# A change to a kernel

A Trainium2 kernel in raw Bass. Each change is traced through the code before it is run; then its result is given, and at the end why.

## The inputs

From the reference program:

~~~python
kernel_name = 'mk_vit_tower_d1_tok_img2048_r4_cd74d9'
~~~

The reference program's inputs, by name, type and shape:

~~~text
x: float32 [16, 256, 64, 2]
L0_tok_log_dt: float32 [256]
L0_tok_B_ri: float32 [256, 64, 2]
L0_tok_inv_A_real: float32 [256, 64]
L0_tok_A_imag: float32 [256, 64]
L0_attn_w_qkv: float32 [512, 1536]
L0_attn_b_qkv: float32 [1536]
L0_attn_pool_q: float32 [4, 512]
L0_attn_w_lm_qkv: float32 [512, 1536]
L0_attn_b_lm_qkv: float32 [1536]
L0_attn_w_lm_out: float32 [512, 512]
L0_attn_b_lm_out: float32 [512]
L0_attn_w_l2t_q: float32 [512, 512]
L0_attn_b_l2t_q: float32 [512]
L0_attn_w_l2t_out: float32 [512, 512]
L0_attn_b_l2t_out: float32 [512]
L0_attn_w_lm_kv: float32 [512, 1024]
L0_attn_b_lm_kv: float32 [1024]
L0_attn_w_out: float32 [512, 512]
L0_attn_b_out: float32 [512]
L0_attn_w_gate: float32 [512, 32]
L0_attn_b_gate: float32 [32]
L0_ffn_w_gate: float32 [2048, 512]
L0_ffn_w_up: float32 [2048, 512]
L0_ffn_w_down: float32 [512, 2048]
~~~

## The kernel

This version passes the check below. Parts that the changes do not touch are left out, as marked.

~~~python
import math
from contextlib import ExitStack, contextmanager
import concourse.bass as bass
import numpy as np
from concourse import mybir
ALU = mybir.AluOpType
ACT = mybir.ActivationFunctionType
AX = mybir.AxisListType
F32 = mybir.dt.float32
BF16 = mybir.dt.bfloat16
FP8 = mybir.dt.float8e4
U32 = mybir.dt.uint32
P = 128
BATCH = 16
TOK = 256
D = 512
NST = 64
H = 32
DH = 16
# ... lines 20 to 24 left out
I = 2048
KC = D // P
QB = 32
# ... lines 28 to 31 left out
ROUND = 1.5 * 2.0 ** 23
# ... lines 33 to 42 left out
def shape_constants():
# ... lines 44 to 46 left out
    inv = (np.float32(1.0) / np.float32(10000.0) ** (np.arange(0, DH, 2, dtype=np.float32) / np.float32(DH)))
# ... lines 48 to 68 left out
class Steps:
    def __init__(self, eng, sem, per=0, turn=None):
        self.eng, self.sem, self.per, self.turn, self.n = eng, sem, per, turn, 0
    def mark(self, ins):
        ins.then_inc(self.sem, 1)
        self.n += 1
        return self.n
    def wait(self, n):
        self.eng.wait_ge(self.sem, n if self.turn is None else self.turn * self.per + n)
    def __call__(self, ins):
        self.wait(self.mark(ins))
    def end(self):
        assert self.n == self.per, f"steps per turn: {self.n}"
class PerTile:
    def __init__(self, sem, per=1):
        self.sem, self.per = sem, per
    def credit(self, eng):
        eng.sem_inc(self.sem, 2 * self.per)
    def upto(self, t, j=None):
        return t * self.per + (2 * self.per + (self.per if j is None else j))
    def done(self, t, back):
        return t * self.per + (3 - back) * self.per
def tokenizer(nc, A, consts_d, h_d):
    CH = 8
    NCH = TOK // CH
    ctx = ExitStack()
    with ctx:
        def sb(name, shape, dt=F32):
            return ctx.enter_context(nc.sbuf_tensor(name, shape, dt))
        def sem(name):
            return nc.alloc_semaphore(name)
# ... lines 100 to 118 left out
        ps = [ctx.enter_context(nc.psum_tensor(f"tk_ps{i}", [P, 512], F32)) for i in range(8)]
# ... lines 120 to 125 left out
        ident = c("ident")
# ... lines 127 to 150 left out
        block = ctx.enter_context(nc.Block())
# ... lines 152 to 213 left out
        def _(pool):
# ... lines 215 to 217 left out
            for ri in range(2):
                for a in range(2):
                    src = xin[:, a].rearrange("p c (n r) -> p c n r", r=2)[:, :, :, ri]
# ... lines 221 to 382 left out
def three_parts(nc, dve, st, row, parts, tmp):
    st(dve.tensor_copy(parts[0:1, 0], row))
    st(dve.tensor_tensor(tmp, row, parts[0:1, 0], ALU.subtract))
    st(dve.tensor_copy(parts[0:1, 1], tmp))
    st(dve.tensor_tensor(tmp, tmp, parts[0:1, 1], ALU.subtract))
    st(dve.tensor_copy(parts[0:1, 2], tmp))
class PoolAttention:
    def __init__(self, nc, ctx, name):
        def sb(n, shape, dt=F32):
            return ctx.enter_context(nc.sbuf_tensor(f"{name}_{n}", shape, dt))
        def count(n, per=1):
            return PerTile(nc.alloc_semaphore(f"{name}_{n}"), per)
# ... lines 395 to 398 left out
        self.pT = sb("pT", [P, 2, P])
        self.lmx = sb("lmx", [P, KC, 2, 8, M])
        self.zeroed = nc.alloc_semaphore(f"{name}_zeroed")
# ... lines 402 to 431 left out
    def tensor_transpose(self, pe, t, bank, ident):
        pe.wait_ge(self.prob.sem, self.prob.upto(t))
        pe.transpose(bank[:, P:2 * P], self.pa[:].rearrange("p b s -> p (b s)"), ident).then_inc(self.ptp.sem, 1)
# ... lines 435 to 446 left out
    def vector_pick(self, dve, t, bank, headm, out):
        dve.wait_ge(self.sums.sem, self.sums.upto(t))
        dve.wait_ge(self.lm.sem, self.lm.done(t, 1))
        dve.tensor_tensor(self.lmx[:].rearrange("p c b h m -> p (c b) h m"),
                          bank[:, 0:256].rearrange("p (c h m) -> p c h m", c=8, h=8),
                          headm[:, None, :, None].to_broadcast([P, 8, 8, M]), ALU.mult).then_inc(self.read.sem, 1)
# ... lines 453 to 456 left out
def attention_local(nc, A, K, h_s, q_s, k_s, v_s, o_s):
    ctx = ExitStack()
    with ctx:
        def sb(name, shape, dt=F32):
            return ctx.enter_context(nc.sbuf_tensor("al_" + name, shape, dt))
        def sem(name):
            return nc.alloc_semaphore("al_" + name)
        def count(name, per=1):
            return PerTile(sem(name), per)
        c = K.c
# ... lines 467 to 474 stand in the diff
        pq = sb("pq", [P, KC, M])
        pqs = sb("pqs", [P, KC, 8, M])
        kpar = sb("kpar", [P, 2])
# ... lines 478 to 487 left out
        r1 = sb("r1", [P, 2 * H, DH])
        r2 = sb("r2", [P, 2 * H, DH])
        qk = sb("qk", [P, 2 * D])
        tg = sb("tg", [P, H])
        omg = sb("omg", [P, 2, H])
        v = sb("v", [P, 2, D])
        vbd = sb("vbd", [P, 2, 2, 4, KC, 2, DH + 1])
        qT = sb("qT", [P, 2, KC, P])
        kT = sb("kT", [P, 2, KC, P])
# ... lines 497 to 506 stand in the diff
        s_b3 = sem("s_b3")
        s_set = sem("s_set")
        s_pset = sem("s_pset")
        hx_in = [count(f"hx_in{u}", 16) for u in range(2)]
        xn_r, xt_p, xT_r, gate_p, qkv_p, rope_r, qk_r, v_r, tg_r = (count(n) for n in (
            "xnc", "xtp", "xTc", "gatep", "qkvp", "rope", "qkc", "vc", "tgc"))
        qT_p, qT_r, kT_p, kT_r, kbd_r, pv_p, o_r = (count(n) for n in (
            "qTp", "qTc", "kTp", "kTc", "kbdc", "pvp", "oc"))
        s_p = count("sp", 4)
        sub_r = count("sub", 4)
        exp_r = count("exp", 4)
        pt_p = count("ptp", 4)
        pt_a = count("pta", 2)
        pt_d = count("ptd", 2)
        v_out, qk_out, o_out = ([count(f"{n}_out{T}", per) for T in range(2)] for n, per in (
            ("v", 16), ("qk", 32), ("o", 16)))
# ... lines 523 to 529 stand in the diff
        def _(sp):
            sp.dma_start(w[:], A["L0_attn_w_qkv"].rearrange("(c p) n -> p c n", p=P)).then_inc(s_w, 16)
            sp.dma_start(wg[:], A["L0_attn_w_gate"].rearrange("(c p) n -> p c n", p=P)).then_inc(s_w, 16)
            sp.dma_start(b_row[:, 0:3 * D], A["L0_attn_b_qkv"].rearrange("(a n) -> a n", a=1)).then_inc(s_wl, 16)
            sp.dma_start(b_row[:, 3 * D:], A["L0_attn_b_gate"].rearrange("(a n) -> a n", a=1)).then_inc(s_wl, 16)
            for cc in range(KC):
                sp.dma_start(pq[:, cc], A["L0_attn_pool_q"][:, cc * P:(cc + 1) * P].rearrange("m p -> p m")
                             ).then_inc(s_wl, 16)
            for q in (*hx_in, *v_out, *qk_out, *o_out):
# ... lines 539 to 544 stand in the diff
            with sp.Fori(0, BATCH) as i:
                for T in range(2):
                    sp.wait_ge(xn_r.sem, xn_r.upto(i * 2 + T))
                    sp.dma_start(hx[:, T], h_s[bass.ds((i + 1) % BATCH, 1), T * P:(T + 1) * P].rearrange(
                        "a p d -> (a p) d")).then_inc(hx_in[T].sem, 16)
                for T in range(2):
                    t = i * 2 + T
                    row = lambda x: x[bass.ds(t, 1)].rearrange("a p d -> (a p) d")
                    sp.wait_ge(v_r.sem, v_r.upto(t))
                    sp.dma_start(row(v_s), v[:, T]).then_inc(v_out[T].sem, 16)
                    sp.wait_ge(qT_r.sem, qT_r.upto(t))
                    sp.dma_start(row(q_s), qT[:, T].rearrange("p c t -> p (c t)")).then_inc(qk_out[T].sem, 16)
                    sp.wait_ge(kT_r.sem, kT_r.upto(t))
# ... lines 558 to 567 stand in the diff
            pool.memset(att.pT[:], 0.0).then_inc(att.zeroed, 1)
            qk_r.credit(pool)
            def rope_sum(t):
                pool.wait_ge(rope_r.sem, rope_r.upto(t))
# ... lines 572 to 584 stand in the diff
            act.wait_ge(att.zeroed, 1)
            def x_and_gate(t):
                act.wait_ge(xt_p.sem, xt_p.upto(t))
                act.activation(xT[:].rearrange("p c t -> p (c t)"), ps[:, 6], ACT.Copy).then_inc(xT_r.sem, 1)
                act.wait_ge(gate_p.sem, gate_p.upto(t))
                act.wait_ge(rope_r.sem, rope_r.done(t, 1))
                act.activation(tg[:], ps[:, 6, 0:H], ACT.Tanh, scale=0.5).then_inc(tg_r.sem, 1)
            def values(t, i, T):
                act.wait_ge(qkv_p.sem, qkv_p.upto(t))
                act.wait_ge(v_out[T].sem, v_out[T].done(i, 1))
                act.activation(v[:, T], ps[:, 6], ACT.Copy)
# ... lines 596 to 599 left out
                ins.then_inc(v_r.sem, 1)
            x_and_gate(0)
            values(0, 0, 0)
            with act.Fori(0, BATCH) as i:
                for T in range(2):
                    t = i * 2 + T
                    act.wait_ge(qT_p.sem, qT_p.upto(t))
                    act.wait_ge(qk_out[T].sem, qk_out[T].done(i, 1))
                    act.activation(qT[:, T].rearrange("p c t -> p (c t)"), ps[:, 4], ACT.Copy).then_inc(qT_r.sem, 1)
                    act.wait_ge(kT_p.sem, kT_p.upto(t))
                    act.activation(kT[:, T].rearrange("p c t -> p (c t)"), ps[:, 5], ACT.Copy).then_inc(kT_r.sem, 1)
                    att.scalar_exp(act, t, ps[:, 7])
                    x_and_gate(t + 1)
                    for g in range(4):
                        act.wait_ge(sub_r.sem, sub_r.upto(t, g + 1))
                        act.activation(p[:, g], p[:, g], ACT.Exp).then_inc(exp_r.sem, 1)
                    att.scalar_copy(act, t, ps[:, 7])
                    for g in (0, 2):
# ... lines 618 to 623 stand in the diff
            dve.memset(ones3[:], 1.0).then_inc(s_set, 1)
            dve.wait_ge(s_pset, 1)
            for T in range(2):
                dve.memset(vbd[0:S, T, :, :, :, 0, DH:DH + 1], 1.0)
# ... lines 628 to 634 stand in the diff
                                 c("headm")[:, None, :, None].to_broadcast([P, KC, 8, M]), ALU.mult))
            st(dve.tensor_scalar(pqs[:], pqs[:], SCALE, None, ALU.mult))
            dve.sem_inc(s_b3, 1)
            for q in (xn_r, rope_r, kbd_r, sub_r, pt_d, o_r):
                q.credit(dve)
            att.credits(None, None, dve)
            def norm(i, ls):
                for T in range(2):
                    dve.wait_ge(hx_in[T].sem, hx_in[T].upto(i))
                    ls.mark(dve.bn_stats(bn[:, T], hx[:, T]))
                ls.wait(ls.n)
                dve.sem_inc(s_tick, 1)
# ... lines 647 to 650 left out
                for T in range(2):
                    dve.wait_ge(xt_p.sem, xt_p.done(i * 2 + T, 2))
                    dve.tensor_scalar(xn[:, T], hx[:, T], y1[:, T:T + 1], nmr[:, T:T + 1], ALU.mult, ALU.add
                                      ).then_inc(xn_r.sem, 1)
            def rope(t, i, T):
                dve.wait_ge(tg_r.sem, tg_r.upto(t))
                dve.wait_ge(o_out[T].sem, o_out[T].done(i, 1))
                dve.tensor_scalar(omg[:, T], tg[:], -0.5, 0.5, ALU.mult, ALU.add)
                dve.tensor_scalar(o[:, T, D:], tg[:], 0.5, 0.5, ALU.mult, ALU.add)
                dve.wait_ge(qkv_p.sem, qkv_p.upto(t))
# ... lines 661 to 663 left out
                rs = c("rope_s")[:, T * DH:(T + 1) * DH]
                dve.tensor_tensor(r1[:], x, rc[:, None, :].to_broadcast([P, 2 * H, DH]), ALU.mult)
                for e in range(2):
# ... lines 667 to 676 stand in the diff
                    dve.wait_ge(s_p.sem, s_p.done(t, 1))
                    for r in range(2):
                        ins = dve.tensor_scalar(kbd[:, :, :, r].rearrange("p c b s -> p (c b) s"),
# ... lines 680 to 683 left out
                    dve.wait_ge(s_p.sem, s_p.upto(t))
                    ls(dve.tensor_reduce(mx[:], ps[:, 0:4].rearrange("p b (h s) -> p (b h) s", s=S), AX.X, ALU.max))
                    dve.wait_ge(pt_p.sem, pt_p.done(t, 1))
                    for g in range(4):
                        dve.tensor_tensor(p[:, g].rearrange("p (h s) -> p h s", s=S),
                                          ps[:, g].rearrange("p (h s) -> p h s", s=S),
                                          mx[:, 8 * g:8 * g + 8, None].to_broadcast([P, 8, S]), ALU.subtract
                                          ).then_inc(sub_r.sem, 1)
# ... lines 692 to 697 stand in the diff
                        dve.tensor_copy(pT[:, g], ps[:, g]).then_inc(pt_d.sem, 1)
                    att.vector_pick(dve, t, ps[:, 7, 256:], c("headm"), lambda b: K.lmfT[
                        :, :, bass.ds(i * NL + (2 * T + b) * M, M)])
                    dve.wait_ge(pv_p.sem, pv_p.upto(t))
                    pv = ps[:, 0:2, 0:272].rearrange("p b (k r d) -> p b k r d", k=8, r=2)
                    for b in range(2):
                        ls.mark(dve.reciprocal(rden[:, 16 * b:16 * b + 16].rearrange("p (k r) -> p k r", r=2),
                                               pv[:, b, :, :, DH]))
                    ls.wait(ls.n)
# ... lines 707 to 709 left out
                    for g in range(4):
                        k0 = 4 * (g % 2)
                        ins = dve.tensor_tensor(
                            o[:, T, 0:D].rearrange("p (c g r d) -> p g c r d", c=KC, g=4, r=2)[:, g],
                            pv[:, g // 2, k0:k0 + 4, :, 0:DH],
                            rg[:, 8 * g:8 * g + 8].rearrange("p (c r) -> p c r", r=2)[:, :, :, None]
                            .to_broadcast([P, KC, 2, DH]), ALU.mult)
                    ins.then_inc(o_r.sem, 1)
# ... lines 718 to 724 stand in the diff
            pe.wait_ge(s_set, 2)
            pe.wait_ge(s_dset, 9)
            def project(t, T):
                pe.wait_ge(xn_r.sem, xn_r.upto(t))
                pe.wait_ge(v_r.sem, v_r.done(t, 1))
                for k in range(KC):
                    ins = pe.transpose(ps[:, 6, k * P:(k + 1) * P], xn[:, T, k * P:(k + 1) * P], ident)
                ins.then_inc(xt_p.sem, 1)
                pe.wait_ge(xT_r.sem, xT_r.upto(t))
                for out, n, rhs, first in ((ps[:, 6, 0:H], 3, wg, None), (ps[:, 4], 0, w, qT_r), (ps[:, 5], 1, w, kT_r),
                                           (ps[:, 6], 2, w, tg_r)):
# ... lines 736 to 744 left out
                    if n == 3:
                        ins.then_inc(gate_p.sem, 1)
                ins.then_inc(qkv_p.sem, 1)
            project(0, 0)
            with pe.Fori(0, BATCH) as i:
                for T in range(2):
                    t = i * 2 + T
                    pe.wait_ge(qk_r.sem, qk_r.upto(t))
                    for k in range(KC):
                        ins = pe.transpose(ps[:, 4, k * P:(k + 1) * P], qk[:, k * P:(k + 1) * P], ident)
                    ins.then_inc(qT_p.sem, 1)
                    for k in range(KC):
                        ins = pe.transpose(ps[:, 5, k * P:(k + 1) * P], qk[:, D + k * P:D + (k + 1) * P], ident)
                    ins.then_inc(kT_p.sem, 1)
                    pe.wait_ge(kT_r.sem, kT_r.upto(t))
                    pe.wait_ge(att.read.sem, att.read.done(t, 1))
                    for k in range(KC):
                        ins = pe.matmul(ps[32 * k:32 * k + 32, 7, 0:P], pqs[:, k].rearrange("p h m -> p (h m)"),
                                        kT[:, T, k], start=True, stop=True)
                    ins.then_inc(att.scores.sem, 1)
# ... lines 765 to 770 stand in the diff
                    pe.wait_ge(qT_r.sem, qT_r.upto(t))
                    pe.wait_ge(kbd_r.sem, kbd_r.upto(t))
                    for k in range(KC):
                        for b in range(2):
                            for g in range(4):
                                rows = slice(32 * g, 32 * g + 32)
                                ins = pe.matmul(ps[b * S:(b + 1) * S, g, k * P:(k + 1) * P],
                                                qT[rows, T, k, b * S:(b + 1) * S],
                                                kbd[rows, k, b].rearrange("p r s -> p (r s)"),
                                                start=False, stop=True, skip_group_check=True)
                    ins.then_inc(s_p.sem, 4)
                    project(t + 1, 1 - T)
                    att.tensor_transpose(pe, t, ps[:, 7], ident)
                    for g in range(4):
                        pe.wait_ge(exp_r.sem, exp_r.upto(t, g + 1))
                        for k in range(KC):
                            ins = pe.transpose(ps[:, g, k * P:(k + 1) * P], p[:, g, k * P:(k + 1) * P], ident)
                        ins.then_inc(pt_p.sem, 1)
                    att.tensor_sums(pe, t, ps[:, 7, 256:], v[:, T])
                    for g in range(4):
                        if g == 0:
                            pe.wait_ge(pt_a.sem, pt_a.upto(t, 1))
                            pe.wait_ge(pt_d.sem, pt_d.upto(t, 1))
                        elif g == 2:
                            pe.wait_ge(pt_a.sem, pt_a.upto(t, 2))
                        elif g == 3:
                            pe.wait_ge(pt_d.sem, pt_d.upto(t, 2))
                        for k in range(KC):
                            for b in range(2):
                                kk = 4 * (g % 2) + k
                                ins = pe.matmul(ps[b * S:(b + 1) * S, g // 2, 34 * kk:34 * kk + 34],
                                                pT[:, g, k * P + b * S:k * P + (b + 1) * S],
# ... lines 803 to 808 stand in the diff
        def sb(name, shape, dt=F32):
            return ctx.enter_context(nc.sbuf_tensor("la_" + name, shape, dt))
        def sem(name):
            return nc.alloc_semaphore("la_" + name)
        c = K.c
        ident = c("ident")
        w, wo, wq = sb("w", [P, KC, 3 * D]), sb("wo", [P, KC, D]), sb("wq", [P, KC, D])
# ... lines 816 to 823 left out
        pT = sb("pT", [P, 2, 4, 512])
# ... lines 825 to 828 left out
        ps = ctx.enter_context(nc.psum_tensor("la_ps", [P, 8, 512], F32))
        s_w, s_w2 = sem("w_in"), sem("w2_in")
# ... lines 831 to 833 left out
        s_lot, s_lotc, s_op, s_lm, s_qp, s_q = (sem(n) for n in ("lot", "lotc", "op", "lm", "qp", "qc"))
        block = ctx.enter_context(nc.Block())
        @block.sync
        def _(sp):
            sp.dma_start(w[:], A["L0_attn_w_lm_qkv"].rearrange("(c p) n -> p c n", p=P)).then_inc(s_w, 16)
            sp.dma_start(bqk[:], A["L0_attn_b_lm_qkv"][0:2 * D].rearrange("(c p) -> p c", p=P)).then_inc(s_w, 16)
            sp.dma_start(bv[:], A["L0_attn_b_lm_qkv"][2 * D:].partition_broadcast(P)).then_inc(s_w, 16)
            sp.dma_start(wo[:], A["L0_attn_w_lm_out"].rearrange("(c p) n -> p c n", p=P)).then_inc(s_w2, 16)
            sp.dma_start(bo[:], A["L0_attn_b_lm_out"].rearrange("(c p) -> p c", p=P)).then_inc(s_w2, 16)
            sp.dma_start(wq[:], A["L0_attn_w_l2t_q"].rearrange("(c p) n -> p c n", p=P)).then_inc(s_w2, 16)
            sp.dma_start(bq[:], A["L0_attn_b_l2t_q"].rearrange("(c p) -> p c", p=P)).then_inc(s_w2, 16)
        @block.scalar
        def _(act):
            act.wait_ge(s_w, 48)
            for m in range(2 * KC):
                act.wait_ge(s_qk_p, m + 1)
                act.activation(qkT[:, m], ps[:, m, 0:ROWS], ACT.Identity, bias=bqk[:, m:m + 1]).then_inc(s_qk, 1)
            for n in range(4):
                for g in range(4):
                    act.wait_ge(s_sub, 4 * n + g + 1)
                    act.activation(p[:, n % 2, g], p[:, n % 2, g], ACT.Exp).then_inc(s_exp, 1)
                for g in (0, 2):
                    act.wait_ge(s_pt, 4 * n + g + 1)
                    act.activation(pT[:, n % 2, g], ps[:, 4 * (n % 2) + g], ACT.Copy).then_inc(s_pta, 1)
            for R in range(2):
                act.wait_ge(s_lot, R + 1)
                act.activation(loT[:, :, R * P:(R + 1) * P], ps[:, R].rearrange("p (c t) -> p c t", c=KC), ACT.Copy
                               ).then_inc(s_lotc, 1)
        @block.vector
        def _(dve):
            dve.tensor_scalar(kpar[:], c("par"), SCALE, None, ALU.mult).then_inc(s_set, 1)
            dve.tensor_copy(mask[:], c("lmask")[:, None, :].to_broadcast([P, 4, P])).then_inc(s_set, 1)
# ... lines 866 to 874 left out
            for R in range(2):
                dve.wait_ge(s_v_p, R + 1)
                dve.tensor_tensor(v[:, R, :, 0:DH], ps[:, R].rearrange("p (h d) -> p h d", d=DH),
                                  bv[:].rearrange("p (h d) -> p h d", d=DH), ALU.add).then_inc(s_v, 1)
            for n in range(4):
# ... lines 880 to 889 left out
                for g in (1, 3):
                    dve.wait_ge(s_pt, 4 * n + g + 1)
                    dve.tensor_copy(pT[:, u, g], ps[:, 4 * u + g]).then_inc(s_ptd, 1)
# ... lines 893 to 903 left out
            for m in range(KC):
                dve.wait_ge(s_op, m + 1)
                dve.scalar_tensor_tensor(K.lmfT[:, m], ps[:, 4 + m, 0:ROWS], bo[:, m:m + 1], K.lmfT[:, m],
                                         ALU.add, ALU.add).then_inc(s_lm, 1)
# ... lines 908 to 912 left out
        def _(pe):
# ... lines 914 to 928 left out
            def scores(n):
# ... lines 930 to 935 left out
                for j in range(2):
                    for g in range(4):
                        rows = slice(32 * g, 32 * g + 32)
# ... lines 939 to 980 left out
def landmarks_from_tokens(nc, K, k_s, v_s):
    ctx = ExitStack()
    with ctx:
        def sb(name, shape, dt=F32):
            return ctx.enter_context(nc.sbuf_tensor("lt_" + name, shape, dt))
        def count(name, per=1):
            return PerTile(nc.alloc_semaphore("lt_" + name), per)
# ... lines 988 to 990 left out
        ps = ctx.enter_context(nc.psum_tensor("lt_ps", [P, 8, 512], F32))
        kv_in = [count(f"kv_in{T}", 32) for T in range(2)]
        ql_r = count("qlc")
        s_d = nc.alloc_semaphore("lt_d")
        att = PoolAttention(nc, ctx, "lt")
        block = ctx.enter_context(nc.Block())
        @block.sync
        def _(sp):
            for q in kv_in:
                q.credit(sp)
            with sp.Fori(0, BATCH) as i:
                for T in range(2):
                    t = i * 2 + T
                    sp.wait_ge(att.sums.sem, att.sums.done(t, 2))
                    sp.dma_start(kT[:, T].rearrange("p c t -> p (c t)"), k_s[bass.ds(t, 1)].rearrange(
                        "a p d -> (a p) d")).then_inc(kv_in[T].sem, 16)
                    sp.dma_start(v[:, T], v_s[bass.ds(t, 1)].rearrange("a p d -> (a p) d")).then_inc(kv_in[T].sem, 16)
        @block.gpsimd
        def _(pool):
            pool.memset(att.pT[:], 0.0).then_inc(att.zeroed, 1)
        @block.scalar
        def _(act):
            att.credits(None, act, None)
            act.wait_ge(att.zeroed, 1)
            with act.Fori(0, BATCH) as i:
                for T in range(2):
                    t = i * 2 + T
                    att.scalar_exp(act, t, ps[:, 2 * T])
                    att.scalar_copy(act, t, ps[:, 2 * T])
# ... lines 1020 to 1041 left out
        def _(pe):
            att.credits(pe, None, None)
            with pe.Fori(0, BATCH) as i:
                for T in range(2):
                    t = i * 2 + T
                    pe.wait_ge(kv_in[T].sem, kv_in[T].upto(i))
                    pe.wait_ge(ql_r.sem, ql_r.upto(t))
                    pe.wait_ge(att.ptc.sem, att.ptc.done(t, 2))
                    for b in range(2):
                        for k in range(KC):
                            ins = pe.matmul(ps[32 * k:32 * k + 32, 2 * T, b * S:(b + 1) * S],
                                            ql[:, T, b, k].rearrange("p h m -> p (h m)"),
                                            kT[:, T, k, b * S:(b + 1) * S], start=True, stop=True)
                    ins.then_inc(att.scores.sem, 1)
                    att.tensor_transpose(pe, t, ps[:, 2 * T], c("ident"))
                    pe.wait_ge(att.read.sem, att.read.done(t, 2))
                    att.tensor_sums(pe, t, ps[:, 2 * T + 1], v[:, T])
def landmark_keys(nc, A, K, gv_s):
    ctx = ExitStack()
    with ctx:
        def sb(name, shape, dt=F32):
            return ctx.enter_context(nc.sbuf_tensor("lk_" + name, shape, dt))
        def sem(name):
            return nc.alloc_semaphore("lk_" + name)
# ... lines 1066 to 1068 left out
        ps = ctx.enter_context(nc.psum_tensor("lk_ps", [P, 8, 512], F32))
        s_w, s_op, s_lm, s_kp, s_vp, s_v, s_out = (sem(n) for n in ("w", "op", "lm", "kp", "vp", "v", "out"))
        block = ctx.enter_context(nc.Block())
        @block.sync
        def _(sp):
            sp.dma_start(wo[:], A["L0_attn_w_l2t_out"].rearrange("(c p) n -> p c n", p=P)).then_inc(s_w, 16)
            sp.dma_start(wkv[:], A["L0_attn_w_lm_kv"].rearrange("(c p) n -> p c n", p=P)).then_inc(s_w, 16)
            sp.dma_start(bo[:], A["L0_attn_b_l2t_out"].rearrange("(c p) -> p c", p=P)).then_inc(s_w, 16)
            sp.dma_start(bk[:], A["L0_attn_b_lm_kv"][0:D].rearrange("(c p) -> p c", p=P)).then_inc(s_w, 16)
            sp.dma_start(bv[:], A["L0_attn_b_lm_kv"][D:].partition_broadcast(P)).then_inc(s_w, 16)
            for R in range(2):
                sp.wait_ge(s_v, R + 1)
                sp.dma_start(gv_s[R * P:(R + 1) * P], gv[:, R]).then_inc(s_out, 16)
            sp.wait_ge(s_out, 32)
        @block.vector
        def _(dve):
            dve.wait_ge(s_w, 80)
            for m in range(KC):
                dve.wait_ge(s_op, m + 1)
                dve.scalar_tensor_tensor(K.lmfT[:, m], ps[:, m, 0:ROWS], bo[:, m:m + 1], K.lmfT[:, m],
                                         ALU.add, ALU.add).then_inc(s_lm, 1)
            for m in range(KC):
                dve.wait_ge(s_kp, m + 1)
                dve.tensor_scalar(K.gkT[:, m], ps[:, 4 + m, 0:ROWS], bk[:, m:m + 1], SCALE, ALU.add, ALU.mult)
            for R in range(2):
                dve.wait_ge(s_vp, R + 1)
                dve.tensor_tensor(gv[:, R], ps[:, R], bv[:], ALU.add).then_inc(s_v, 1)
# ... lines 1096 to 1114 left out
EXP_MASK = 0x7F800000
def block_exponents(eng, st, x, ebits, inv, back, inv_offset, back_offset):
    lo, hi = 3 << 23, 249 << 23
    st(eng.tensor_reduce(ebits.bitcast(F32), x, AX.X, ALU.max, apply_absolute_value=True))
    st(eng.tensor_scalar(ebits, ebits, EXP_MASK, None, ALU.bitwise_and))
# ... lines 1120 to 1196 stand in the diff
    st(dve.tensor_scalar(t.bitcast(U32), ve.bitcast(U32), 1, None, ALU.logical_shift_right))
    st(dve.tensor_scalar(y.bitcast(U32), t.bitcast(U32), -1.0, float(RSQRT_SEED), ALU.mult, ALU.add))
    for _ in range(3):
# ... lines 1200 to 1204 left out
        st(dve.tensor_scalar(t, t, -0.5, 1.5, ALU.mult, ALU.add))
        st(dve.tensor_tensor(y, y, t, ALU.mult))
def attention_global(nc, A, K, h_s, q_s, o_s, gv_s, h1_s):
    ctx = ExitStack()
    with ctx:
        def sb(name, shape, dt=F32):
            return ctx.enter_context(nc.sbuf_tensor("ag_" + name, shape, dt))
        def sem(name):
            return nc.alloc_semaphore("ag_" + name)
        def count(name, per=1):
            return PerTile(sem(name), per)
        c = K.c
        ident = c("ident")
        w = sb("w", [P, KC, D])
        b_row, b_tmp = sb("b_row", [1, D]), sb("b_tmp", [1, D])
        b_parts, b3, ones3 = sb("b_parts", [1, 3, D], BF16), sb("b3", [3, D], BF16), sb("ones3", [3, P], BF16)
# ... lines 1221 to 1226 left out
        p, pT = sb("p", [P, 2, D]), sb("pT", [P, 2, KC, P])
# ... lines 1228 to 1234 left out
        eb, inv, back = sb("eb", [P, 32], U32), sb("inv", [P, 32]), sb("back", [P, 32])
        ps = ctx.enter_context(nc.psum_tensor("ag_ps", [P, 7, 512], F32))
        psx = ctx.enter_context(nc.psum_tensor("ag_psx", [P, 8, P], BF16))
        s_w, s_wl, s_b3, s_set, s_d = (sem(n) for n in ("w_in", "wl", "b3s", "set", "d"))
# ... lines 1239 to 1242 left out
        s_p, sub_r, exp_r, sg_r, pt_p, pt_r, pv_p, a2_r, a_r, at_p, at_r = (count(n) for n in (
            "s", "sub", "exp", "sgr", "ptp", "ptr", "pv", "a2_r", "a_r", "atp", "atr"))
        h1_r, ex_r, xv_r, xq_r, xt_p, xt_r = (count(n) for n in ("h1r", "exr", "xvr", "xqr", "xtp", "xtr"))
        op_p, h1_t = count("op", 2), count("h1t", 2)
        h1_out = count("h1_out", 32)
        block = ctx.enter_context(nc.Block())
# ... lines 1249 to 1253 left out
        def _(sp):
            sp.dma_start(w[:], A["L0_attn_w_out"].rearrange("(c p) n -> p c n", p=P)).then_inc(s_w, 16)
            sp.dma_start(b_row[:], A["L0_attn_b_out"].rearrange("(a n) -> a n", a=1)).then_inc(s_wl, 16)
# ... lines 1257 to 1262 left out
            def both(x, src, q, i, cols):
                ii = element(i)
                sp.dma_start(x, src[bass.ds(ii * 2, 2), :, cols].rearrange("a p d -> p a d")).then_inc(q.sem, 16)
# ... lines 1266 to 1276 left out
            for i in range(3):
                if i:
                    sp.wait_ge(s_p.sem, s_p.upto(i - 1))
# ... lines 1280 to 1286 left out
                if i == 0:
                    sp.wait_ge(s_b3, 1)
                    for k in range(3):
                        sp.dma_start(b3[k:k + 1], b_parts[0:1, k]).then_inc(s_w, 16)
# ... lines 1291 to 1294 left out
            sp.wait_ge(s_p.sem, s_p.upto(2))
            queries(3)
            with sp.Fori(0, BATCH) as j:
# ... lines 1298 to 1302 left out
                sp.sem_inc(s_ticks, 1)
                gates(j + 3)
                sp.wait_ge(gbd_r.sem, gbd_r.upto(j + 2))
                sp.sem_inc(s_ticks, 1)
                values(j + 3)
                sp.wait_ge(s_p.sem, s_p.upto(j + 3))
# ... lines 1309 to 1354 left out
        def _(act):
# ... lines 1356 to 1364 left out
            def rows(i):
# ... lines 1366 to 1388 left out
        def _(dve):
# ... lines 1390 to 1432 left out
            blocks = lambda x: x.rearrange("p b (k s) -> p (b k) s", s=QB)
# ... lines 1434 to 1469 left out
        def _(pe):
# ... lines 1471 to 1495 left out
            def rows(i):
# ... lines 1497 to 1538 left out
def ffn(nc, K, h1_s, out):
    ctx = ExitStack()
    with ctx:
        def sb(name, shape, dt=F32):
            return ctx.enter_context(nc.sbuf_tensor("ff_" + name, shape, dt))
        def count(name, per=1):
            return PerTile(nc.alloc_semaphore("ff_" + name), per)
# ... lines 1546 to 1549 left out
        eb, inv, back = sb("eb", [P, 16], U32), sb("inv", [P, 16]), sb("back", [P, 2, 16])
        zT = sb("zT", [P, 2, KC, P], BF16)
        h1, y = sb("h1", [P, 2, D]), sb("y", [P, 2, D])
        ps = ctx.enter_context(nc.psum_tensor("ff_ps", [P, 6, 512], F32))
# ... lines 1554 to 1558 left out
        s_d = nc.alloc_semaphore("ff_d")
        s_tick, s_tickp = (nc.alloc_semaphore(f"ff_tick{k}") for k in range(2))
        block = ctx.enter_context(nc.Block())
        NP = 2 * NC
        @block.sync
        def _(sp):
            for q in (*h1_in, *y_out):
                q.credit(sp)
            with sp.Fori(0, BATCH) as i:
                for T in range(2):
                    t = i * 2 + T
                    sp.wait_ge(y_r.sem, y_r.done(t, 2))
                    sp.dma_start(h1[:, T], h1_s[bass.ds(t, 1)].rearrange("a p d -> (a p) d")
                                 ).then_inc(h1_in[T].sem, 16)
                for T in range(2):
                    sp.wait_ge(y_r.sem, y_r.upto(i * 2 + T))
                    sp.dma_start(out[bass.ds(i, 1), T * P:(T + 1) * P].rearrange("a p d -> (a p) d"), y[:, T]
                                 ).then_inc(y_out[T].sem, 16)
            for q in y_out:
                sp.wait_ge(q.sem, q.upto(BATCH - 1))
# ... lines 1579 to 1599 left out
        def _(pool):
            zq_r.credit(pool)
            with pool.Fori(0, BATCH) as i:
                for j in range(NP):
                    q, u = i * NP + j, j % 2
                    pool.wait_ge(z8_r.sem, z8_r.upto(q))
                    pool.wait_ge(zt_p.sem, zt_p.done(q, 2))
                    pool.sem_inc(s_tickp, 1)
                    pool.tensor_tensor(zq[:, u].rearrange("p (k s) -> p k s", s=QB),
                                       z8[:, u].rearrange("p (k s) -> p k s", s=QB),
                                       back[:, u, :, None].to_broadcast([P, 16, QB]), ALU.mult
                                       ).then_inc(zq_r.sem, 1)
        @block.vector
        def _(dve):
# ... lines 1614 to 1621 left out
            with dve.Fori(0, BATCH) as i:
                ls = Steps(dve, s_d, NP * 6, i)
                for j in range(NP):
# ... lines 1625 to 1633 left out
                    dve.sem_inc(s_tick, 1)
# ... lines 1635 to 1681 left out
class Kept:
    def __init__(self, nc, ctx):
        self.cst = ctx.enter_context(nc.sbuf_tensor("cst", [P, NCONST], F32))
        self.identb = ctx.enter_context(nc.sbuf_tensor("identb", [P, P], BF16))
# ... lines 1686 to 1690 left out
        self.wgT = ctx.enter_context(nc.sbuf_tensor("wgT", [P, KC, I], BF16))
        self.wuT = ctx.enter_context(nc.sbuf_tensor("wuT", [P, KC, I], BF16))
        self.wdT = ctx.enter_context(nc.sbuf_tensor("wdT", [P, I // P, D], BF16))
# ... lines 1694 to 1697 left out
def load_constants(nc, K, consts_d):
    with nc.semaphore("kc_in") as s_in, nc.semaphore("kc_set") as s_set, nc.Block() as block:
        @block.sync
        def _(sp):
            sp.dma_start(K.cst[:], consts_d).then_inc(s_in, 16)
        @block.vector
        def _(dve):
            dve.wait_ge(s_in, 16)
            dve.memset(K.eps[:], EPS_LN).then_inc(s_set, 1)
            dve.tensor_copy(K.identb[:], K.c("ident")).then_inc(s_set, 1)
@contextmanager
def phase(nc):
    before = nc.snapshot_sems()
    yield
    nc.clear_and_free_semaphores(nc.allocated_since(before))
    nc.all_engine_barrier()
def build(nc, A, consts_d, out):
    def scratch(name, shape, dt=F32):
        return nc.dram_tensor(name, shape, dt, kind="Internal").ap()
    NT = 2 * BATCH
# ... lines 1718 to 1720 left out
    with ExitStack() as ctx:
        ctx.enter_context(nc.allow_non_contiguous_dma(reason="a few thousand scalars of parameters"))
        with phase(nc):
            tokenizer(nc, A, consts_d, h_s)
        K = Kept(nc, ctx)
        load_constants(nc, K, consts_d)
        with phase(nc):
            attention_local(nc, A, K, h_s, q_s, k_s, v_s, o_s)
        with phase(nc):
            landmark_attention(nc, A, K, None)
        with phase(nc):
            landmarks_from_tokens(nc, K, k_s, v_s)
        gv_s = scratch("gv_s", (ROWS, D))
        with phase(nc):
            landmark_keys(nc, A, K, gv_s)
        h1_s = scratch("h1_s", (NT, P, D))
        with nc.sbuf_tensor("xqT", [P, KC, NT * P], BF16) as K.xqT:
# ... lines 1738 to 1745 stand in the diff
        'L0_attn_b_lm_out', 'L0_attn_w_l2t_q', 'L0_attn_b_l2t_q', 'L0_attn_w_l2t_out', 'L0_attn_b_l2t_out',
        'L0_attn_w_lm_kv', 'L0_attn_b_lm_kv', 'L0_attn_w_out', 'L0_attn_b_out', 'L0_attn_w_gate',
        'L0_attn_b_gate', 'L0_ffn_w_gate', 'L0_ffn_w_up', 'L0_ffn_w_down']
# ... lines 1749 to 1763 left out
    for i, (shape, dtype) in enumerate(_OUTS):
# ... lines 1765 to 1770 left out
~~~

## The check

Each version is built for the chip and then run in the instruction-level simulator with its race detector on. The run must end, and the outputs must be finite and agree with the reference within bounds. A version can fail by a data race, a semaphore race, a deadlock, NaN or inf, wrong values, a read of memory that it has not written, or a refusal by the build. The simulator fills memory that was never written with NaN and refuses most reads of bytes that still belong to an earlier tile.

## Change 1, to the kernel above

~~~diff
--- before.py
+++ after.py
@@ -467,8 +467,6 @@
         ident = c("ident")
         w = sb("w", [P, KC, 3 * D])
         wg = sb("wg", [P, KC, H])
-        b_row = sb("b_row", [1, 3 * D + H])
-        b_tmp = sb("b_tmp", [1, 3 * D + H])
         b_parts = sb("b_parts", [1, 3, 3 * D + H], BF16)
         b3 = sb("b3", [3, 3 * D + H], BF16)
         ones3 = sb("ones3", [3, P], BF16)
@@ -497,10 +495,13 @@
         kbd = sb("kbd", [P, KC, 2, 2, S])
         p = sb("p", [P, 4, 512])
         pT = sb("pT", [P, 4, 512])
+        b_row, b_tmp = (x[0:1].rearrange("p g n -> p (g n)")[:, 0:3 * D + H] for x in (pT, p))
         mx = sb("mx", [P, H])
         rden = sb("rden", [P, H])
         rg = sb("rg", [P, H])
         o = sb("o", [P, 2, D + H])
+        qwt, qv, qe, qq = (sb(n, [P, 3, D]) for n in ("qwt", "qv", "qe", "qq"))
+        qeb, qinv, qback = sb("qeb", [P, 48], U32), sb("qinv", [P, 48]), sb("qback", [P, 48])
         ps = ctx.enter_context(nc.psum_tensor("al_ps", [P, 8, 512], F32))
         s_w = sem("s_w")
         s_wl = sem("s_wl")
@@ -523,7 +524,20 @@
         s_d = sem("s_d")
         s_dset = sem("s_dset")
         s_tick = sem("s_tick")
+        wq_in, wx_r, wv_r, we_r = count("wq_in", 48), count("wx"), count("wv"), count("we")
+        wq_r, wt_p, wt_r = count("wq", 3), count("wtp", 3), count("wtr", 3)
+        s_pw, s_pset_w = sem("s_pw"), sem("s_pset_w")
         att = PoolAttention(nc, ctx, "ap")
+        def weight_sources(n):
+            wg_, wu_, wd_ = A["L0_ffn_w_gate"], A["L0_ffn_w_up"], A["L0_ffn_w_down"]
+            m = n % BATCH
+            return (wg_[bass.ds(m * P, P), :], wu_[bass.ds(m * P, P), :],
+                    wd_[bass.ds((m % 4) * P, P), bass.ds((m // 4) * D, D)])
+        def weight_targets(n):
+            return (K.wgT[:, :, bass.ds(n * P, P)], K.wuT[:, :, bass.ds(n * P, P)],
+                    K.wdT[:, bass.ds((n // 4) * KC, KC), bass.ds((n % 4) * P, P)])
+        blocks = lambda x: x.rearrange("p (k s) -> p k s", s=QB)
+        spread = lambda x: x[:, :, None].to_broadcast([P, 16, QB])
         pvx = ps[:, 6].rearrange("p (c g r d) -> p g c r d", c=KC, g=4, r=2)
         block = ctx.enter_context(nc.Block())
         @block.sync
@@ -539,6 +553,13 @@
                 q.credit(sp)
             for T in range(2):
                 sp.dma_start(hx[:, T], h_s[0, T * P:(T + 1) * P]).then_inc(hx_in[T].sem, 16)
+            wq_in.credit(sp)
+            def weights(n):
+                sp.wait_ge(wv_r.sem, wv_r.done(n, 1))
+                for u, x in enumerate(weight_sources(n)):
+                    sp.dma_start(qwt[:, u], x).then_inc(wq_in.sem, 16)
+            weights(0)
+            weights(1)
             sp.wait_ge(s_b3, 1)
             for k in range(3):
                 sp.dma_start(b3[k:k + 1], b_parts[0:1, k]).then_inc(s_w, 16)
@@ -558,10 +579,13 @@
                     sp.dma_start(row(k_s), kT[:, T].rearrange("p c t -> p (c t)")).then_inc(qk_out[T].sem, 16)
                     sp.wait_ge(o_r.sem, o_r.upto(t))
                     sp.dma_start(row(o_s), o[:, T]).then_inc(o_out[T].sem, 16)
+                    if T == 0:
+                        weights(i + 2)
             for q in (*v_out, *qk_out, *o_out):
                 sp.wait_ge(q.sem, q.upto(BATCH - 1))
             for q in hx_in:
                 sp.wait_ge(q.sem, q.upto(BATCH))
+            sp.wait_ge(wq_in.sem, wq_in.upto(BATCH + 1))
         @block.gpsimd
         def _(pool):
             pool.memset(vbd[:], 0.0).then_inc(s_pset, 1)
@@ -572,13 +596,37 @@
                 pool.wait_ge(kT_p.sem, kT_p.done(t, 1))
                 pool.tensor_tensor(qk[:].rearrange("p (h d) -> p h d", d=DH), r1[:], r2[:], ALU.add
                                    ).then_inc(qk_r.sem, 1)
+            def scaled(n):
+                pool.wait_ge(wx_r.sem, wx_r.upto(n))
+                for u in range(3):
+                    ins = pool.tensor_tensor(blocks(qv[:, u]), blocks(qwt[:, u]), spread(qinv[:, 16 * u:16 * u + 16]),
+                                             ALU.mult)
+                ins.then_inc(wv_r.sem, 1)
+            def rounded(n, ls):
+                pool.wait_ge(we_r.sem, we_r.upto(n))
+                for u in range(3):
+                    ls(pool.tensor_tensor(qv[:, u], qv[:, u], qe[:, u], ALU.add))
+                    ls(pool.tensor_tensor(qv[:, u], qv[:, u], qe[:, u], ALU.subtract))
+                    pool.wait_ge(wt_p.sem, wt_p.upto(n - 1, u + 1))
+                    pool.tensor_tensor(blocks(qq[:, u]), blocks(qv[:, u]), spread(qback[:, 16 * u:16 * u + 16]),
+                                       ALU.mult).then_inc(wq_r.sem, 1)
+            wv_r.credit(pool)
+            wq_r.credit(pool)
             rope_sum(0)
+            scaled(0)
+            rounded(0, Steps(pool, s_pset_w, 6))
             with pool.Fori(0, BATCH) as i:
                 for T in range(2):
                     rope_sum(i * 2 + T + 1)
+                    if T == 0:
+                        scaled(i + 1)
+                    else:
+                        ls = Steps(pool, s_pw, 6, i)
+                        rounded(i + 1, ls)
+                        ls.end()
         @block.scalar
         def _(act):
-            for q in (xT_r, v_r, tg_r, qT_r, kT_r, exp_r, pt_a):
+            for q in (xT_r, v_r, tg_r, qT_r, kT_r, exp_r, pt_a, wt_r):
                 q.credit(act)
             att.credits(None, act, None)
             act.wait_ge(s_pset, 1)
@@ -618,6 +666,10 @@
                         act.wait_ge(pt_p.sem, pt_p.upto(t, g + 1))
                         act.activation(pT[:, g], ps[:, g], ACT.Copy).then_inc(pt_a.sem, 1)
                     values(t + 1, i + T, 1 - T)
+                    for u, out in list(enumerate(weight_targets(i)))[2 * T:2 * T + 2]:
+                        act.wait_ge(wt_p.sem, wt_p.upto(i, u + 1))
+                        act.activation(out, ps[:, 2 + u % 2].rearrange("p (k r) -> p k r", k=KC), ACT.Copy
+                                       ).then_inc(wt_r.sem, 1)
         @block.vector
         def _(dve):
             st = Steps(dve, s_dset)
@@ -628,7 +680,7 @@
                 ins = dve.memset(vbd[S:P, T, :, :, :, 1, DH:DH + 1], 1.0)
             ins.then_inc(s_set, 1)
             dve.wait_ge(s_wl, 16 * 6)
-            three_parts(nc, dve, st, b_row[:], b_parts, b_tmp[:])
+            three_parts(nc, dve, st, b_row, b_parts, b_tmp)
             st.mark(dve.tensor_copy(caus[:], c("causal")[:, None, :].to_broadcast([P, 8, S])))
             st.mark(dve.tensor_scalar(kpar[:], c("par"), SCALE, None, ALU.mult))
             st(dve.tensor_tensor(pqs[:], pq[:, :, None, :].to_broadcast([P, KC, 8, M]),
@@ -667,10 +719,27 @@
                     ins = dve.tensor_tensor(r2[:, :, e::2], x[:, :, 1 - e::2],
                                             rs[:, None, e::2].to_broadcast([P, 2 * H, DH // 2]), ALU.mult)
                 ins.then_inc(rope_r.sem, 1)
+            def exponents(n, ls):
+                dve.wait_ge(wq_in.sem, wq_in.upto(n))
+                dve.wait_ge(wq_r.sem, wq_r.done(n, 1))
+                block_exponents(dve, ls, qwt[:].rearrange("p u (k s) -> p (u k) s", s=QB), qeb[:], qinv[:], qback[:],
+                                2, -2)
+                ls.wait(ls.n)
+                dve.sem_inc(wx_r.sem, 1)
+            def binades(n, ls):
+                dve.wait_ge(wv_r.sem, wv_r.upto(n))
+                ls(dve.tensor_scalar(qe[:].bitcast(U32), qv[:].bitcast(U32), EXP_MASK, None, ALU.bitwise_and))
+                ls.mark(dve.tensor_scalar(qe[:], qe[:], 1.0, ROUND / 2, ALU.max, ALU.mult))
+                ls(dve.tensor_scalar(qv[:], qv[:], 6.0, -6.0, ALU.min, ALU.max))
+                dve.sem_inc(we_r.sem, 1)
+            wx_r.credit(dve)
+            we_r.credit(dve)
             norm(0, st)
             rope(0, 0, 0)
+            exponents(0, st)
+            binades(0, st)
             with dve.Fori(0, BATCH) as i:
-                ls = Steps(dve, s_d, 30, i)
+                ls = Steps(dve, s_d, 38, i)
                 for T in range(2):
                     t = i * 2 + T
                     dve.wait_ge(kT_r.sem, kT_r.upto(t))
@@ -692,6 +761,9 @@
                     att.vector_norm(dve, t, ls)
                     if T == 0:
                         norm(i + 1, ls)
+                        exponents(i + 1, ls)
+                    else:
+                        binades(i + 1, ls)
                     rope(t + 1, i + T, 1 - T)
                     for g in (1, 3):
                         dve.wait_ge(pt_p.sem, pt_p.upto(t, g + 1))
@@ -718,7 +790,7 @@
                 ls.end()
         @block.tensor
         def _(pe):
-            for q in (xt_p, gate_p, qkv_p, qT_p, kT_p, s_p, pt_p, pv_p):
+            for q in (xt_p, gate_p, qkv_p, qT_p, kT_p, s_p, pt_p, pv_p, wt_p):
                 q.credit(pe)
             att.credits(pe, None, None)
             pe.wait_ge(s_w, 16 * 5)
@@ -765,6 +837,7 @@
                     pe.wait_ge(pt_a.sem, pt_a.done(t, 1))
                     pe.wait_ge(pt_d.sem, pt_d.done(t, 1))
                     pe.wait_ge(o_r.sem, o_r.done(t, 1))
+                    pe.wait_ge(wt_r.sem, wt_r.upto(i, 2) if T else wt_r.done(i, 1))
                     for g in range(4):
                         pe.matmul(ps[:, g], K.identb[:], caus[:].rearrange("p h s -> p (h s)"),
                                   start=True, stop=False, skip_group_check=True)
@@ -803,6 +876,11 @@
                                                 vbd[:, T, b, g, k].rearrange("p r d -> p (r d)"),
                                                 start=True, stop=True)
                     ins.then_inc(pv_p.sem, 1)
+                    for u in (range(2) if T == 0 else range(2, 3)):
+                        pe.wait_ge(wq_r.sem, wq_r.upto(i, u + 1))
+                        for k in range(KC):
+                            ins = pe.transpose(ps[:, 2 + u % 2, k * P:(k + 1) * P], qq[:, u, k * P:(k + 1) * P], ident)
+                        ins.then_inc(wt_p.sem, 1)
 def landmark_attention(nc, A, K, L):
     ctx = ExitStack()
     with ctx:
@@ -1120,77 +1198,6 @@
     st(eng.tensor_scalar(ebits, ebits, float(lo), float(hi), ALU.max, ALU.min))
     st.mark(eng.tensor_scalar(inv.bitcast(U32), ebits, -1.0, float((254 + inv_offset) << 23), ALU.mult, ALU.add))
     st(eng.tensor_scalar(back, ebits.bitcast(F32), 2.0 ** back_offset, None, ALU.mult))
-def quantize_weights(nc, A, K):
-    ctx = ExitStack()
-    UN = 12
-    NI = 4
-    with ctx:
-        def sb(name, shape, dt=F32):
-            return ctx.enter_context(nc.sbuf_tensor("qw_" + name, shape, dt))
-        def count(name, per=1):
-            return PerTile(nc.alloc_semaphore("qw_" + name), per)
-        wt = sb("wt", [P, 2, D])
-        v, e, t = sb("v", [P, D]), sb("e", [P, D]), sb("t", [P, D])
-        eb, inv, back = sb("eb", [P, 16], U32), sb("inv", [P, 16]), sb("back", [P, 16])
-        qc = sb("qc", [P, D], BF16)
-        q = sb("q", [P, 2, D], BF16)
-        ps = [ctx.enter_context(nc.psum_tensor(f"qw_ps{u}", [P, 8, P], BF16)) for u in range(2)]
-        w_in = [count(f"in{u}", 16) for u in range(2)]
-        q_r, tr_p, cp = count("q"), count("tr"), count("cp")
-        s_d = nc.alloc_semaphore("qw_d")
-        block = ctx.enter_context(nc.Block())
-        def units(i):
-            wg, wu, wd = A["L0_ffn_w_gate"], A["L0_ffn_w_up"], A["L0_ffn_w_down"]
-            for n in range(4):
-                rows = bass.ds((i * 4 + n) * P, P)
-                yield wg[rows, :], K.wgT[:, :, rows]
-                yield wu[rows, :], K.wuT[:, :, rows]
-                yield wd[bass.ds(i * P, P), n * D:(n + 1) * D], K.wdT[:, 4 * n:4 * n + 4, bass.ds(i * P, P)]
-        @block.sync
-        def _(sp):
-            for c_ in w_in:
-                c_.credit(sp)
-            with sp.Fori(0, NI) as i:
-                for n, (src, _) in enumerate(units(i)):
-                    sp.wait_ge(q_r.sem, q_r.done(i * UN + n, 2))
-                    sp.dma_start(wt[:, n % 2], src).then_inc(w_in[n % 2].sem, 16)
-        @block.scalar
-        def _(act):
-            cp.credit(act)
-            with act.Fori(0, NI) as i:
-                for n, (_, dst) in enumerate(units(i)):
-                    act.wait_ge(tr_p.sem, tr_p.upto(i * UN + n))
-                    act.activation(dst, ps[n % 2][:, 0:KC], ACT.Copy).then_inc(cp.sem, 1)
-        @block.vector
-        def _(dve):
-            q_r.credit(dve)
-            with dve.Fori(0, NI) as i:
-                st = Steps(dve, s_d, UN * 11, i)
-                for n in range(UN):
-                    u = n % 2
-                    dve.wait_ge(w_in[u].sem, w_in[u].upto(i * (UN // 2) + n // 2))
-                    b3 = lambda x: x.rearrange("p (k s) -> p k s", s=QB)
-                    spread = lambda x: x[:, :, None].to_broadcast([P, 16, QB])
-                    block_exponents(dve, st, b3(wt[:, u]), eb[:], inv[:], back[:], 2, -2)
-                    st(dve.tensor_tensor(b3(v[:]), b3(wt[:, u]), spread(inv[:]), ALU.mult))
-                    st(dve.tensor_scalar(e[:].bitcast(U32), v[:].bitcast(U32), EXP_MASK, None, ALU.bitwise_and))
-                    st(dve.tensor_scalar(e[:], e[:], 1.0, ROUND / 2, ALU.max, ALU.mult))
-                    st(dve.tensor_tensor(t[:], v[:], e[:], ALU.add))
-                    st(dve.tensor_tensor(t[:], t[:], e[:], ALU.subtract))
-                    st(dve.tensor_scalar(qc[:], t[:], 6.0, -6.0, ALU.min, ALU.max))
-                    dve.wait_ge(tr_p.sem, tr_p.done(i * UN + n, 2))
-                    dve.tensor_tensor(b3(q[:, u]), b3(qc[:]), spread(back[:]), ALU.mult).then_inc(q_r.sem, 1)
-                st.end()
-        @block.tensor
-        def _(pe):
-            tr_p.credit(pe)
-            with pe.Fori(0, NI) as i:
-                for n in range(UN):
-                    pe.wait_ge(q_r.sem, q_r.upto(i * UN + n))
-                    pe.wait_ge(cp.sem, cp.done(i * UN + n, 2))
-                    for k in range(KC):
-                        ins = pe.transpose(ps[n % 2][:, k], q[:, n % 2, k * P:(k + 1) * P], K.identb[:])
-                    ins.then_inc(tr_p.sem, 1)
 RSQRT_SEED = 0x5F3759DF
 def rsqrt_steps(dve, st, var, ve, y, t, pair=False):
     st(dve.tensor_scalar(ve, var, EPS_LN, None, ALU.add))
@@ -1738,8 +1745,6 @@
             with phase(nc):
                 attention_global(nc, A, K, h_s, q_s, o_s, gv_s, h1_s)
             with phase(nc):
-                quantize_weights(nc, A, K)
-            with phase(nc):
                 ffn(nc, K, h1_s, out)
 _INS = ['x', 'L0_tok_log_dt', 'L0_tok_B_ri', 'L0_tok_inv_A_real', 'L0_tok_A_imag', 'L0_attn_w_qkv',
         'L0_attn_b_qkv', 'L0_attn_pool_q', 'L0_attn_w_lm_qkv', 'L0_attn_b_lm_qkv', 'L0_attn_w_lm_out',
~~~

### Trace

1. The hunks in order.
   - `b_row`, `b_tmp` become views of partition 0 of `pT` and `p`. New SBUF: `qwt`, `qv`, `qe`, `qq` (6 KiB each) and `qeb`, `qinv`, `qback`.
   - New counters `wq_in`(48), `wx`, `wv`, `we`, `wq`(3), `wtp`(3), `wtr`(3), and `s_pw`, `s_pset_w`. Source and target slices are added.
   - SP: `weights(0)`, `weights(1)`, then `weights(i + 2)` at T=0, and a final wait.
   - Pool: `scaled`, `rounded`. ACT: copies from banks 2 and 3 into `K.wgT/wuT/wdT`.
   - DVE: `exponents`, `binades`; `Steps` goes from 30 to 38.
   - PE: a wait on `wt_r` before the scores, and transposes into banks 2 and 3.
   - `quantize_weights` and its phase go.

2. Counter arithmetic. Credit adds 2·per; `upto(t)` = (t+3)·per; `done(t, b)` = (t+3−b)·per. So `done(t,1)` = `upto(t-1)`, which the credit meets at t=0. For `per=3`, `upto(t, j)` = 3t+6+j.

3. Does SP stall before the loop? `weights(0)` waits `wv_r >= 2`, met by Pool's credit. `weights(1)` waits `wv_r >= 3`, which needs Pool's `scaled(0)`, which needs `wx_r >= 3` from DVE's `exponents(0, st)`. On DVE that follows `norm(0, st)` and `rope(0,0,0)`. `rope` waits `tg_r` and `qkv_p` from PE `project(0, 0)`, and PE first waits `s_w, 16 * 5` and `s_dset, 9`. The five are two weight loads (`w`, `wg`) plus three `b3` DMAs. Those `b3` DMAs stand after `weights(1)` in SP order:
   `weights(0)` / `weights(1)` / `sp.wait_ge(s_b3, 1)` / `sp.dma_start(b3[k:k + 1], ...).then_inc(s_w, 16)`.
   Before them `s_w` can reach only 32.

4. Is that a real cycle? SP: `weights(1)` waits `wv_r.done(1, 1)` = (1+3−1)·1 = 3. The credit gives 2. The third increment is the `ins.then_inc(wv_r.sem, 1)` of `scaled(0)`. Pool reaches `scaled(0)` after `rope_sum(0)`, which waits `rope_r.upto(0)` = 3: credit 2 plus one from DVE's `rope(0, 0, 0)`. So Pool too is behind `rope(0)`.

5. DVE `rope(0, 0, 0)` opens with `dve.wait_ge(tg_r.sem, tg_r.upto(0))`, value 3. ACT gives the credit of 2, then one increment in `x_and_gate(0)` after `act.wait_ge(xt_p.sem, xt_p.upto(0))` and `gate_p.upto(0)`. Both counters belong to PE's `project(0, 0)`: credit 2 each, and a third only from its transposes and its gate matmul. PE stands before `project` at `pe.wait_ge(s_w, 16 * 5)`.

6. Could another increment lift `s_w` to 80 without the `b3` DMAs? The printed SP lines that increment `s_w` in this phase are `w` (16), `wg` (16) and three of `b3` (48), a total of 80, exactly the PE threshold. `b_row` and `pq` go to `s_wl`, with `16 * 6` = two plus KC=4 loads. Some lines of this function are left out: 599, 649, 736 to 744 and others. The SP body, however, shows between the `@block.sync` header and its loop continuously: the `pq` loop, the credit line, the `hx` loads, `wq_in.credit(sp)`, the two `weights` calls and the `b3` loop. No other engine's printed lines increment `s_w`.

7. Is the line order certain? The hunk `@@ -539,6 +553,13 @@` places the added lines after the `hx` loads and before the context line `sp.wait_ge(s_b3, 1)`, so `weights(1)` precedes `b3`. SP is one instruction stream with its own program counter, and a wait on it holds everything behind it; the overview of the Trainium skill says that each engine has its own stream and meets the others only through semaphores.

8. Does DVE reach `exponents(0)` before `rope(0)` by any path? The printed order is `norm(0, st)`, `rope(0, 0, 0)`, `exponents(0, st)`. `norm` needs `hx_in`, loaded before the `weights` calls, so it finishes. `s_b3` is incremented before `norm`, so that wait would have been met, but SP is not there yet. `rope` is the stop. The cycle is SP (`wv_r` 3) → Pool (`rope_r` 3) → DVE (`tg_r` 3) → ACT (`xt_p` 3) → PE (`s_w` 80) → SP. Every edge follows from printed waits.

9. A doubt remains on Pool: does `wv_r.credit(pool)` add more than 2? `credit` is `eng.sem_inc(self.sem, 2 * self.per)`, and `count("wv")` has `per` 1, so 2. Could the threshold be lower through `back`? The call is `done(n, 1)` with n=1: 1·1 + (3−1)·1 = 3. It stays at 3. With n=0 it is 2, so only the first load goes out.

10. Bias views. `b_row` is [1, 1568] of `pT` (2048 wide), `b_tmp` the same of `p`. DVE runs `three_parts` to the end through `Steps` before `norm`. The first ACT write of `pT` comes after `pt_p`, and `p` is first written by DVE's subtract, both after `project`. Reuse of those bytes is ordered.

11. PSUM banks 2 and 3. PE writes them after the PV matmuls of banks 0 and 1. Transposes of `qq` wait `wq_r`; the earlier readers of `ps[:, 2]` and `ps[:, 3]` are the `pt_a` and `pt_d` copies, waited at g=2 and g=3. u=2 reuses bank 2 at T=1, after the scores waited `wt_r.upto(i, 2)`. The next tile's scores wait `wt_r.done(i,1)`, 3(i+2), which is all three copies of the previous trip. Ordered.

12. Step counts. `block_exponents` shows its reduce, mask, clamp, `inv` mark and `back`: five steps. `binades` adds three. 30+8 = 38 agrees. Pool's `rounded` has 2·3 = 6, agreeing with its `per`.

13. Slices. For `weight_sources(n)`, `m` runs 0 to 15, and `wd` uses rows `(m % 4) * P`, columns `(m // 4) * D`. Targets `(n // 4) * KC` and `(n % 4) * P` match the removed `4 * n:4 * n + 4` and `i * P`. Pool's operands are all in SBUF, which it may access.

14. Weighing. The places in steps 10 to 13 hold on the printed lines. The cycle of steps 3 to 9 depends on no timing: SP must issue the three `b3` loads for PE to start, and it is held before them at `weights(1)` by a count that only work after PE's first projection supplies. No output can be written before it, so a stopped run is the forecast, met before any value or race in the main loop.

Verdict before the run: it deadlocks (chance of passing: 3 in 100).

### Result

The version deadlocked.

~~~text
DeadlockException: Deadlock detected!
simulate(): machine quiescent with 6 timeline(s) still parked — deadlock:
  Core 0: DVE waits for ACT, ACT waits for PE, PE waits for SP, SP waits for PL, PL waits for DVE.
  The program has branches, so an instruction said to be still to come may never run.
  Core 0: DVE is stuck at I-1252 (EventSemaphore, just before kernel.py:710): al_tgc (Sem117) is 2 and must be >= 3. ACT I-997 (Activation, kernel.py:639) would add 1, but comes 3 instructions after I-994, where ACT is stuck; 2 more instructions would add to it.
  Core 0: ACT is stuck at I-994 (Activation, kernel.py:636): al_xtp (Sem110) is 2 and must be >= 3. PE I-1612 (Matmult, kernel.py:803) would add 1, but comes 5 instructions after I-1607, where PE is stuck; 2 more instructions would add to it.
  Core 0: PE is stuck at I-1607 (EventSemaphore, just before kernel.py:803): al_s_w (Sem102) is 32 and must be >= 80. SP I-773 (DMACopy, kernel.py:565) would add 16, but comes 3 instructions after I-769, where SP is stuck; 2 more instructions would add to it.
  Core 0: SP is stuck at I-769 (DMACopy, kernel.py:560): al_wv (Sem142) is 2 and must be >= 3. PL I-891 (TensorTensor, kernel.py:602) would add 1, but comes 4 instructions after I-886, where PL is stuck; 1 more instruction would add to it.
  Core 0: PL is stuck at I-886 (EventSemaphore, just before kernel.py:597): al_rope (Sem114) is 2 and must be >= 3. DVE I-1259 (TensorTensor, kernel.py:719) would add 1, but comes 6 instructions after I-1252, where DVE is stuck; 2 more instructions would add to it.
~~~

## Trying a fix

Steps 3 to 9 found this fault: SP is parked in `weights(1)` at `al_wv` 2 of 3, while PE needs `al_s_w` 80 and has 32. The repair must issue the three `b3` loads before that wait; moving the call below them keeps both prefetches.

~~~diff
--- before.py
+++ after.py
@@ -560,8 +560,8 @@
                     sp.dma_start(qwt[:, u], x).then_inc(wq_in.sem, 16)
             weights(0)
-            weights(1)
             sp.wait_ge(s_b3, 1)
             for k in range(3):
                 sp.dma_start(b3[k:k + 1], b_parts[0:1, k]).then_inc(s_w, 16)
+            weights(1)
             with sp.Fori(0, BATCH) as i:
                 for T in range(2):
~~~

With the `b3` loads issued, PE, ACT, DVE and Pool can reach `scaled(0)` and lift `al_wv` to 3 without the SP loop. In the loop, `weights(i + 2)` waits for `scaled(i + 1)`, whose inputs were requested one trip earlier. No count or space changes. A race among the reused buffers or a fault in left-out lines could still appear, but the printed waits order each reuse. Chance of passing: 87 in 100.

The patched version passed the check.

The run confirms that the moved call ends the cycle and that the whole change then passes; the patched version was not run on a chip. The patch cures the fault and adds no wait. It gives up no part of the change: both calls before the loop remain, and with the other engines' order unchanged `weights(1)` could never be served ahead of the `b3` loads. SP still waits for `scaled(0)` before its loop. The sentence that the repair must issue the `b3` loads before that wait was too strict: with `exponents(0, st)` before `rope(0, 0, 0)` on DVE and `scaled(0)` before `rope_sum(0)` on Pool, after the credits, `al_wv` would reach 3 without PE. That repair was not run.

## Why change 1 failed

Each engine has its own stream, as the overview of the Trainium skill says, and a wait on it holds everything behind it, so a wait must not stand before work on the same stream that its own count depends on. Before the change, SP waited only for `s_b3` ahead of the `b3` loads, and DVE raises that count before it needs anything from PE. A chip would hang too, since these waits cannot be satisfied there either; not run.

The trace in hindsight. The forecast was right. Steps 3 to 5 decided it, with step 7 fixing the order of SP's lines, and the message repeats step 8's cycle edge for edge.

Step 6 allowed for left-out lines that might increment `s_w`; the message settles that, since it names an SP DMA and two more instructions as the increments still to come. Step 9's count is settled by it as well.

The failing run stopped before it could test the doubts closed in steps 10, 11 and 13. The patched version keeps those lines and passes. Step 12's total of 38 leans on the old 30, part of which counts left-out lines, but the assert in `Steps.end` checks it and Pool's 6 while the kernel is built, and this version was built.

To carry over. When a prefetch that waits on another engine is added to a start-up queue, follow its wait back and check whether it needs any load or increment issued later on that same queue. Do this with the counter's credit included, for the first trips before the loop.
